# A change to a kernel

A Trainium2 kernel in raw Bass. Each change is traced through the code before it is run; then its result is given, and at the end why.

## The inputs

From the reference program:

~~~python
kernel_name = 'mk_metaformer_d1_conv_nhwc128_r4_95fa12'
_drawn_inputs = setup_inputs
def setup_inputs(seed: int=0):
    np.random.seed(seed)
    _w = jnp.asarray
    def _rec_inputs():
        import jax
        import jax.numpy as jnp
        _gk = jax.random.key(seed)
        x = -0.000125 + 0.9999 * jax.random.normal(jax.random.fold_in(_gk, 1), (16, 32, 32, 32), jnp.float32)
        return x
    x = _rec_inputs()
    def _L0_conv_setup():
        import jax, jax.numpy as jnp
        import numpy as np
        N, C, H, W = (16, 32, 32, 32)
        key = jax.random.key(seed)
        ks = jax.random.split(key, 11)
        u = lambda k, shape: jax.random.uniform(k, shape, jnp.float32, 0.1, 0.9)
        return {'x': jax.random.normal(ks[0], (N, C, H, W), jnp.float32), 'Wq': jax.random.normal(ks[1], (C, C), jnp.float32) / np.float32(np.sqrt(C)), 'Wk': jax.random.normal(ks[2], (C, C), jnp.float32) / np.float32(np.sqrt(C)), 'Wv': jax.random.normal(ks[3], (C, C), jnp.float32) / np.float32(np.sqrt(C)), 'rq': u(ks[4], (C, H, H)), 'rk': u(ks[5], (C, H, H)), 'rv': u(ks[6], (C, H, H)), 'Gq': u(ks[7], (1,)), 'Gk': u(ks[8], (1,)), 'Gv1': u(ks[9], (1,)), 'Gv2': u(ks[10], (1,))}
    _L0_conv_all = _L0_conv_setup()
    _L0_conv_in = {k: v for k, v in _L0_conv_all.items() if k in ('Wq', 'Wk', 'Wv', 'rq', 'rk', 'rv', 'Gq', 'Gk', 'Gv1', 'Gv2')}
    del _L0_conv_all
    def _L0_ffn_setup():
        import jax, jax.numpy as jnp
        import numpy as np
        BN_EPS = 1e-05
        key = jax.random.key(seed)
        k1, k2, k3 = jax.random.split(key, 3)
        B, T, I, H = (16, 512, 32, 32)
        x = jax.random.normal(k1, (B, T, I), dtype=jnp.float32)
        W = jax.random.normal(k2, (H, I), dtype=jnp.float32) * (1.0 / np.sqrt(I))
        V = jnp.linalg.qr(jax.random.normal(k3, (H, H), dtype=jnp.float32))[0]
        gamma = jnp.ones((H,), dtype=jnp.float32)
        beta = jnp.zeros((H,), dtype=jnp.float32)
        return {'x': x, 'W': W, 'V': V, 'gamma': gamma, 'beta': beta}
    _L0_ffn_all = _L0_ffn_setup()
    _L0_ffn_in = {k: v for k, v in _L0_ffn_all.items() if k in ('W', 'V', 'gamma', 'beta')}
    del _L0_ffn_all
    return {'x': x, 'L0_conv_Wq': _L0_conv_in['Wq'], 'L0_conv_Wk': _L0_conv_in['Wk'], 'L0_conv_Wv': _L0_conv_in['Wv'], 'L0_conv_rq': _L0_conv_in['rq'], 'L0_conv_rk': _L0_conv_in['rk'], 'L0_conv_rv': _L0_conv_in['rv'], 'L0_conv_Gq': _L0_conv_in['Gq'], 'L0_conv_Gk': _L0_conv_in['Gk'], 'L0_conv_Gv1': _L0_conv_in['Gv1'], 'L0_conv_Gv2': _L0_conv_in['Gv2'], 'L0_ffn_W': _L0_ffn_in['W'], 'L0_ffn_V': _L0_ffn_in['V'], 'L0_ffn_gamma': _L0_ffn_in['gamma'], 'L0_ffn_beta': _L0_ffn_in['beta']}
def setup_inputs(seed=0):
    import zlib
    import numpy as np
    out = dict(_drawn_inputs(seed))
    spreads = {'L0_ffn_gamma': (1.0, 0.6), 'L0_ffn_beta': (0.0, 0.456)}
    factors = {'L0_conv_rq': 3.801, 'L0_conv_rk': 6.431}
    for name, (base, spread) in spreads.items():
        noise = np.random.default_rng([zlib.crc32(name.encode()), seed]).standard_normal(out[name].shape)
        drawn = base * np.exp(spread * noise) if base else spread * noise
        out[name] = jnp.asarray(drawn.astype(out[name].dtype))
    for name, factor in factors.items():
        out[name] = (out[name] * factor).astype(out[name].dtype)
    return out
~~~

## The kernel

This version passes the check below. Parts that the changes do not touch are left out, as marked.

~~~python
from contextlib import ExitStack
import concourse.bass as bass
from concourse import mybir
P = 128
G = 4
Q = 4
C = 32
COLS = Q * C * C
IMG = C * C
BANK = 512
ROWS = 4
STREAMS = 4
SEG = C // STREAMS
GROUPS = SEG // ROWS
UNITS = 2 * Q
HALF = C // 2
PIECES4 = C // ROWS
CHUNKS = 4
RUN = 2
# ... lines 20 to 36 left out
def metaformer_kernel(nc, x, Wq, Wk, Wv, rq, rk, rv, Gq, Gk, Gv1, Gv2, W, V, gamma, beta, out):
    d = float(C) ** 0.5
    x_dram = x.rearrange("(q g) c i j -> q (g c) (i j)", g=G)
    out_dram = out.rearrange("(q g) c i j -> (g c) q (i j)", g=G)
    with ExitStack() as ctx:
        def sb(name, shape, dt=F32):
            return ctx.enter_context(nc.sbuf_tensor(name, shape, dt))
        def sem(name):
            return ctx.enter_context(nc.semaphore(name))
        spread4 = sb("spread4", [P, Q, G, IMG])
        xin = sb("xin", [P, Q, C, C])
        y_tile = sb("y_tile", [P, COLS])
        u_tile = sb("u_tile", [P, COLS])
        v_tile = sb("v_tile", [P, COLS])
        rel_tile = sb("rel_tile", [P, COLS])
        att_tile = sb("att_tile", [P, COLS])
# ... lines 53 to 61 left out
        v_t = v_tile[:, :].rearrange("p (j g c) -> p j g c", j=C, g=G)
        states = v_tile[:, :].rearrange("p (i q c) -> p i q c", i=C, q=Q)
        rel = rel_tile[:, :].rearrange("p (b g i j) -> p b g i j", b=2, g=G, i=HALF)
# ... lines 65 to 67 left out
        first_sums = att_tile[:, 0:Q * BANK].rearrange("p (q i j) -> p q i j", q=Q, i=HALF)
# ... lines 69 to 71 left out
        wx_q = att_tile[:, :].rearrange("p (i q c) -> p i q c", i=C, q=Q)
# ... lines 73 to 76 left out
        square = sb("square", [P, 2, IMG])
        stat = sb("stat", [P, 4, Q, C])
        soft = sb("soft", [P, 2, CHUNKS, C])
        stat2 = sb("stat2", [P, 4, UNITS, HALF])
        warm = sb("warm", [P, 2, STREAMS, Q, C + 1])
        wsmall = sb("wsmall", [P, 5, C])
        wturned = sb("wturned", [P, 3, C])
        m_fac = sb("m_fac", [P, C])
        w_bd = sb("w_bd", [P, 3, P])
        r_fac = sb("r_fac", [P, C, C])
        rv_t = sb("rv_t", [P, C, C])
        spread = sb("spread", [2 * C, P])
        gates = sb("gates", [P, 4])
        affine = sb("affine", [P, 2])
        average = sb("average", [P, G, C])
# ... lines 92 to 98 stand in the diff
        first_beta, first_shift = from_half[:, 0:1], from_half[:, 1:2]
        ln1_eps = sb("ln1_eps", [P, 1])
        ln2_eps = sb("ln2_eps", [P, 1])
        bn_eps = sb("bn_eps", [P, 1])
        table_load = sb("table_load", [P, 1])
        diff = square[:, :, :].rearrange("p b (k m) -> p (b k) m", k=2)
        agreed = sb("agreed", [P, 1])
        diffsum = sb("diffsum", [P, 1])
        repeat_flag = sb("repeat_flag", [1, 1], I32)
        ps = ctx.enter_context(nc.psum_tensor("ps", [P, 8, BANK], F32))
        names = """x_in0 x_in1 x_in2 x_in3 x_in4 wqk_in w_in r_in_s rv_in gates_in gates2_in affine_in zeros average_set
        spread_zero0 spread_zero1 spread_zero2 spread_zero3 y_in0 y_in1 y_in2 y_in3 att_in0 att_in1
        nought_set eps1_set eps2_set bn_eps_set ones_set blank_set turned wv_set w_spread
        m_product m_set w_set r_product r_ready rv_scaled rv_set
        ln_sum ln_mean ln_centred_dve ln_centred ln_squared ln_sum2 ln_std ln_rstd y_ready_dve y_ready_pool y_turned_act
# ... lines 114 to 120 stand in the diff
        f_marked f_start f_seeded f_preact f_state f_turned""".split()
        S = {n: sem(n) for n in names}
        block = ctx.enter_context(nc.Block())
        def bank(k):
            return ps[:, k, :]
        def group(g):
            return slice(C * g, C * (g + 1))
        SCORE_A, SCORE_B = 2, 0
        SIDE = [6, 7]
        R_BANK = 0
# ... lines 131 to 136 stand in the diff
                eng.wait_ge(S["y_ready_pool"], q)
            else:
                eng.wait_ge(S["y_ready_dve"], {0: 2, 3: 3}[q])
        def in_pairs(t):
            return t.rearrange("p (b jp i t) -> p b i jp t", b=2, i=HALF, t=RUN)
        def by_pairs(t):
            return t.rearrange("p i (jp t) -> p i jp t", t=RUN)
        def recip_of(n):
            return soft[:, 1, n // 2, HALF * (n % 2):HALF * (n % 2 + 1)].unsqueeze(2).unsqueeze(3).broadcast_to([P, HALF, C // RUN, RUN])
        def wait_weights(eng, n):
            eng.wait_ge(S["weights_dve" if n % 2 else "weights"], 2 * (n // 2 + 1))
        def unit(t, k):
# ... lines 149 to 154 stand in the diff
            q, row, k = LN_PARTS[n]
            eng.tensor_tensor(y[:, q, row:row + k, :], centred[:, q, row:row + k, :],
                              stat[:, 3, q, row:row + k].unsqueeze(2).broadcast_to([P, k, C]),
                              ALU.mult).then_inc(S[done], 1)
        def round_row(t):
            return (t - WARM) % SEG
        def side(t):
            return ((t - WARM) // SEG) % 2
        def state_out(t, r):
            if t >= WARM:
                return states[:, SEG * r + round_row(t), :, :]
# ... lines 166 to 177 left out
        def count(t, r):
            return STREAMS * t + order(t).index(r) + 1
        STORED = 16 * len(STORES) * STREAMS
        FINAL_SIDE = side(WARM - 1)
        WARM_BANK = 0
# ... lines 183 to 190 left out
        def rec_slot(t, r):
            k = round_row(t) % ROWS
            return ps[:, rec_bank(t, r), P * k:P * (k + 1)]
        def seed_place(n, r):
            t, k = SEEDS[n]
            row, at = SEG * r + round_row(t), round_row(t) % ROWS
            return (bank(rec_bank(t, r))[:, P * at:P * (at + k)],
                    wx[:, row:row + k, :].rearrange("p i m -> p (i m)"))
        WARM_BANK = rec_bank(1, order(1)[-1])
        ACT_SEEDED = [(0, order(1)[-1])]
        DVE_SEEDED = [(n, r) for n in range(len(SEEDS)) for r in order(SEEDS[n][0]) if (n, r) not in ACT_SEEDED]
        def wait_seeded(eng, n, r):
            if (n, r) in ACT_SEEDED:
                eng.wait_ge(S["seeded_act"], ACT_SEEDED.index((n, r)) + 1)
            else:
                eng.wait_ge(S["seeded"], DVE_SEEDED.index((n, r)) + 1)
        def added_on_dve(n, r):
            return (n, order(WARM).index(r)) in ON_DVE
        ADDS = [(n, r) for n in range(len(PIECES)) for r in order(WARM)]
        def wait_added(eng, n, r):
            for own in (True, False):
                before = [k for k, a in enumerate([a for a in ADDS if added_on_dve(*a) == own]) if a[1] == r and a[0] <= n]
                if before:
                    eng.wait_ge(S["added_dve"] if own else S["added_pool"], before[-1] + 1)
        @block.sync
        def _(sp):
# ... lines 217 to 220 left out
            def load_small(k, w, done):
                sp.dma_start(wsmall[:, k, :], bass.AP(w.tensor, 0, [[0, G], [C, C], [1, C]])).then_inc(S[done], 16)
            def load_gate(k, gate, done):
                sp.dma_start(gates[:, k:k + 1], bass.AP(gate.tensor, 0, [[0, P], [1, 1]])).then_inc(S[done], 16)
            def spread_y(q):
                sp.wait_ge(S["y_turned_act"], 2 * (q + 1))
                sp.wait_ge(S[f"spread_zero{q}"], 2 if q in (0, 3) else 1)
                for g in range(G):
                    sp.dma_start(spread4[group(g), q, g, :], turned_y[q][group(g), :]).then_inc(S[f"y_in{q}"], 16)
            def spread_att(n):
                wait_weights(sp, n)
                half, gs = n // 2, slice(2 * (n % 2), 2 * (n % 2) + 2)
                sp.wait_ge(S["score_b_high" if half else "score_a"], 1)
                sp.wait_ge(S["rel_product"], PIECES4 // 2 * (half + 1))
                for q in range(Q):
                    sp.dma_start(spread4[group(q), gs, q, BANK * half:BANK * (half + 1)],
                                 rel_tile[group(q), IMG * n:IMG * (n + 1)].rearrange("p (g k) -> p g k", g=2)
                                 ).then_inc(S[f"att_in{half}"], 16)
# ... lines 239 to 254 left out
            for k, a in enumerate((gamma, beta)):
                sp.dma_start(affine[:, k:k + 1], bass.AP(a.tensor, 0, [[0, G], [1, C], [1, 1]])).then_inc(S["affine_in"], 16)
# ... lines 257 to 260 left out
            for g in range(G):
# ... lines 262 to 282 left out
        def add_back(eng, row, k, r):
            rows = slice(SEG * r + row, SEG * r + row + k)
            at = P * (SEG * r + row)
            return eng.tensor_tensor(result[:, :, rows, :], back[:, at:at + P * k].rearrange("p (q i j) -> p q i j", q=Q, i=k),
                                     x2[:, :, rows, :], ALU.add)
        @block.gpsimd
        def _(pool):
# ... lines 290 to 294 left out
            def ln_centre(n):
                q = LN_PARTS[n][0]
                pool.wait_ge(S["ln_sum"], n + 1)
                nc.gpsimd.tensor_scalar(stat[:, 1, q, :], stat[:, 0, q, :], 1.0 / C, None, ALU.mult).then_inc(S["ln_mean"], 1)
                pool.wait_ge(S["ln_mean"], q)
                nc.gpsimd.tensor_tensor(centred[:, q, :, :], xin[:, q, :, :], stat[:, 1, q, :].unsqueeze(2).broadcast_to([P, C, C]),
                                        ALU.subtract).then_inc(S["ln_centred"], 1)
# ... lines 302 to 311 left out
            pool.wait_ge(S["zeros"], 1)
            pool.wait_ge(S["wv_set"], 1)
            for g in range(G):
                nc.gpsimd.tensor_copy(w_bd[group(g), :, group(g)], wturned[group(g), :, :]).then_inc(S["w_set"], 1)
            pool.wait_ge(S["w_set"], G)
            nc.gpsimd.memset(average[:, :, :], 0.0).then_inc(S["zeros"], 1)
            nc.gpsimd.memset(ln2_eps[:, :], LN2_EPS).then_inc(S["eps2_set"], 1)
            nc.gpsimd.memset(bn_eps[:, :], BN_EPS).then_inc(S["bn_eps_set"], 1)
            nc.gpsimd.memset(ones[:, :], 1.0).then_inc(S["ones_set"], 1)
            nc.gpsimd.memset(blank[:, :], 0.0).then_inc(S["blank_set"], 1)
            nc.gpsimd.memset(warm[:, :, :, :, :], 0.0).then_inc(S["warm_zero"], 1)
# ... lines 323 to 329 stand in the diff
                pool.wait_ge(S["score_max"], n + 1)
                nc.gpsimd.tensor_tensor(att_m[:, n, :, :], att_m[:, n, :, :],
                                        soft[:, 0, n, :].unsqueeze(2).broadcast_to([P, C, C]),
                                        ALU.subtract).then_inc(S["score_shifted"], 1)
            def weigh(n):
                pool.wait_ge(S["weight_recip"], n + 1)
                for g in range(2):
                    nc.gpsimd.tensor_tensor(turned_att[:, n, g, :, :, :], by_pairs(att[:, n, g, :, :]), recip_of(2 * n + g), ALU.mult
                                            ).then_inc(S["weights"], 1)
            shift_scores(0)
            shift_scores(1)
            weigh(0)
            shift_scores(2)
# ... lines 343 to 349 stand in the diff
                nc.gpsimd.tensor_scalar(stat2[:, 1, k, :], stat2[:, 0, k, :], 1.0 / C, None, ALU.mult).then_inc(S["t_mean"], 1)
                pool.wait_ge(S["t_mean"], k + 1)
                nc.gpsimd.tensor_tensor(unit(x2n, k), unit(x2, k), stat2[:, 1, k, :].unsqueeze(2).broadcast_to([P, HALF, C]),
                                        ALU.subtract).then_inc(S["t_centred"], 1)
            def scale(k):
                pool.wait_ge(S["t_rstd"], k + 1)
# ... lines 356 to 381 stand in the diff
                    add_back(nc.gpsimd, *PIECES[n], r).then_inc(S["added_pool"], 1)
        @block.scalar
        def _(act):
            act.wait_ge(S["nought_set"], 1)
            nc.scalar.copy(spread4[:, 1, :, :], nought[:, 0:1].unsqueeze(2).broadcast_to([P, G, IMG])
                           ).then_inc(S["spread_zero1"], 1)
            nc.scalar.preload_act_table(ACT.Sqrt)
            def ln_square(n):
                q, row, k = LN_PARTS[n]
                if n < 2:
                    act.wait_ge(S["ln_centred_dve"], n + 1)
# ... lines 393 to 398 left out
                nc.scalar.activation(square[:, n % 2, 0:C * k], centred[:, q, row:row + k, :].rearrange("p i j -> p (i j)"),
                                     ACT.Square).then_inc(S["ln_squared"], 1)
            def ln_std(n):
# ... lines 402 to 404 left out
                nc.scalar.activation(stat[:, 3, q, row:row + k], stat[:, 2, q, row:row + k], ACT.Sqrt,
                                     bias=ln1_eps[:, :], scale=1.0 / C).then_inc(S["ln_std"], 1)
            def spread_out(k, at):
                act.wait_ge(S["gates_in"], 32)
                act.wait_ge(S["wqk_in"], 32)
                nc.scalar.activation(spread[group(k), :].rearrange("p (g c) -> p g c", g=G),
                                     wsmall[group(k), at, :].unsqueeze(1).broadcast_to([C, G, C]), ACT.Identity,
                                     scale=gates[group(k), k:k + 1]).then_inc(S["w_spread"], 1)
            def u_half(q, k):
                act.wait_ge(S["u_product"], 2 * q + k + 1)
                nc.scalar.copy(u_tile[:, IMG * q + BANK * k:IMG * q + BANK * (k + 1)], bank(SIDE[k])).then_inc(S["u_half"], 1)
            def rel_out(n):
                rows = slice(ROWS * (n % 4), ROWS * (n % 4 + 1))
                act.wait_ge(S["rel_product"], n + 1)
                nc.scalar.copy(rel[:, n // 4, :, rows, :], side_bank(n).rearrange("p (i g j) -> p g i j", i=ROWS, g=G)
# ... lines 420 to 424 left out
            def value_out(n):
                act.wait_ge(S["value_product"], n - EARLY + 1)
                nc.scalar.copy(v_tile[:, BANK * n:BANK * (n + 1)], bank(n)).then_inc(S["value_ready"], 1)
            def turn_y(q):
# ... lines 429 to 431 left out
                if q == 3:
                    act.wait_ge(S["y_in0"], 16 * G)
                for b in range(2):
                    nc.scalar.copy(in_pairs(turned_y[q])[:, b], by_pairs(y[:, q, HALF * b:HALF * (b + 1), :])).then_inc(S["y_turned_act"], 1)
            ln_square(0)
            act.wait_ge(S["m_product"], 1)
            nc.scalar.mul(m_fac[:, :], ps[:, 1, 0:C], 1.0 / d).then_inc(S["m_set"], 1)
# ... lines 439 to 459 left out
            nc.scalar.mul(r_fac[:, :, :], ps[:, R_BANK:R_BANK + 2, :].rearrange("p b (h i) -> p i (b h)", i=C), 1.0 / d
# ... lines 461 to 465 left out
            act.wait_ge(S["y_in1"], 16 * G)
# ... lines 467 to 471 left out
            nc.scalar.activation(first_beta, ps[:, 3, 0:1], ACT.Identity, bias=affine[:, 1:2], scale=0.5).then_inc(S["first_beta"], 1)
            act.wait_ge(S["rv_in"], 16 * G)
            nc.scalar.mul(rv_s, rv_in.rearrange("p (h i) -> p i h", h=C), gates[:, 3:4]).then_inc(S["rv_scaled"], 1)
            nc.scalar.preload_act_table(ACT.Exp)
            for n in range(PIECES4):
                rel_out(n)
            score_exp(0)
            score_exp(1)
            value_out(4)
            value_out(5)
            value_out(6)
            value_out(7)
            score_exp(2)
            score_exp(3)
# ... lines 486 to 491 stand in the diff
            def t_square(k):
                act.wait_ge(S["t_centred"], k + 1)
                if k >= 2:
                    act.wait_ge(S["t_sum2"], k - 1)
                nc.scalar.activation(square[:, k % 2, 0:BANK].rearrange("p (i j) -> p i j", j=C),
                                     unit(x2n, k), ACT.Square).then_inc(S["t_squared"], 1)
            def t_std(k):
                act.wait_ge(S["t_sum2"], k + 1)
                act.wait_ge(S["eps2_set"], 1)
                nc.scalar.activation(stat2[:, 3, k, :], stat2[:, 2, k, :], ACT.Sqrt,
                                     bias=ln2_eps[:, :], scale=1.0 / C).then_inc(S["t_std"], 1)
# ... lines 503 to 512 stand in the diff
            t_std(0)
# ... lines 514 to 541 stand in the diff
                for m, r in ACT_SEEDED:
                    if m == n:
                        if rec_bank(SEEDS[n][0], r) == WARM_BANK:
                            act.wait_ge(S["warmed"], 1)
                        out, rows = seed_place(n, r)
                        nc.scalar.activation(out, rows, ACT.Identity, bias=shift, scale=scl
                                             ).then_inc(S["seeded_act"], 1)
            act.wait_ge(S["first_shift"], 1)
            act.wait_ge(S["warm_zero"], 1)
            for t in range(ROUNDS):
                for r in order(t):
                    if t == 0:
                        nc.scalar.activation(state_out(t, r), wx_q[:, SEG * r + round_row(t), :, :],
                                             ACT.Sigmoid, bias=first_shift, scale=scl).then_inc(S["state"], 1)
# ... lines 556 to 572 left out
        def _(dve):
            nc.vector.memset(spread4[:, 0, 0:2, :], 0.0).then_inc(S["spread_zero0"], 1)
            def ln_sum(n):
# ... lines 576 to 578 left out
                nc.vector.tensor_reduce(stat[:, 0, q, rows], xin[:, q, rows, :], AX_X, ALU.add).then_inc(S["ln_sum"], 1)
            def ln_centre(n):
# ... lines 581 to 583 left out
                nc.vector.scalar_tensor_tensor(out=centred[:, q, rows, :],
                                               in0=stat[:, 0, q, rows].unsqueeze(2).broadcast_to([P, k, C]), scalar=-1.0 / C,
                                               in1=xin[:, q, rows, :], op0=ALU.mult, op1=ALU.add).then_inc(S["ln_centred_dve"], 1)
            def ln_sum2(n):
                q, row, k = LN_PARTS[n]
                dve.wait_ge(S["ln_squared"], n + 1)
                nc.vector.tensor_reduce(stat[:, 2, q, row:row + k],
                                        square[:, n % 2, 0:C * k].rearrange("p (i j) -> p i j", j=C),
                                        AX_X, ALU.add).then_inc(S["ln_sum2"], 1)
# ... lines 593 to 622 left out
            def early_out(n):
                dve.wait_ge(S["early_product"], n + 1)
                nc.vector.tensor_copy(v_tile[:, BANK * n:BANK * (n + 1)], bank(EARLY_BANKS[n])).then_inc(S["early_ready"], 1)
# ... lines 626 to 629 left out
            def score_add(n):
                first = SCORE_A if n < 2 else SCORE_B
# ... lines 632 to 636 left out
                dve.wait_ge(S["rel_ready"], PIECES4 // 2 * (n // 2 + 1))
                gs = slice(2 * (n % 2), 2 * (n % 2) + 2)
                nc.vector.tensor_tensor(att[:, n, :, :, :],
                                        ps[:, first:first + 4, :].rearrange("p b (j g i) -> p g i (b j)", g=G, i=HALF)[:, gs],
                                        rel_x[:, n, :, :, :], ALU.add).then_inc(S["score_sum"], 1)
# ... lines 642 to 644 left out
            def weight_sum(n):
                dve.wait_ge(S["score_exp"], n + 1)
                nc.vector.tensor_reduce(soft[:, 1, n, :], att_m[:, n, :, :], AX_X, ALU.add).then_inc(S["weight_sum"], 1)
                dve.wait_ge(S["weight_sum"], n + 1)
                nc.vector.reciprocal(soft[:, 1, n, :], soft[:, 1, n, :]).then_inc(S["weight_recip"], 1)
            def relv_out(n):
                rows = slice(ROWS * n, ROWS * (n + 1))
                dve.wait_ge(S["relv_product"], n + 1)
                nc.vector.tensor_tensor(x2[:, :, rows, :], bank(4 + n % 4).rearrange("p (i q j) -> p q i j", i=ROWS, q=Q),
                                        xin[:, :, rows, :], ALU.add).then_inc(S["relv_ready"], 1)
            def weigh(n):
                dve.wait_ge(S["weight_recip"], n + 1)
                for g in range(2):
                    nc.vector.tensor_tensor(turned_att[:, n, g, :, :, :], by_pairs(att[:, n, g, :, :]), recip_of(2 * n + g), ALU.mult
# ... lines 659 to 662 left out
            score_max(1)
            weight_sum(0)
            weight_sum(1)
            weigh(1)
            score_add(2)
            score_max(2)
            score_add(3)
            score_max(3)
            weight_sum(2)
            weight_sum(3)
            weigh(3)
# ... lines 674 to 691 stand in the diff
                nc.vector.tensor_reduce(stat2[:, 2, k, :], square[:, k % 2, 0:BANK].rearrange("p (m j) -> p m j", j=C),
                                        AX_X, ALU.add).then_inc(S["t_sum2"], 1)
            def t_rstd(k):
                dve.wait_ge(S["t_std"], k + 1)
                nc.vector.reciprocal(stat2[:, 3, k, :], stat2[:, 3, k, :]).then_inc(S["t_rstd"], 1)
# ... lines 697 to 766 stand in the diff
            dve.wait_ge(S["bn_rstd"], 1)
            nc.vector.tensor_tensor(scl, std, affine[:, 0:1], ALU.mult).then_inc(S["bn_scale"], 1)
            dve.wait_ge(S["bn_scale"], 1)
            dve.wait_ge(S["bn_mean_s"], 1)
            dve.wait_ge(S["first_beta"], 1)
            nc.vector.scalar_tensor_tensor(out=first_shift, in0=scl, scalar=negmean, in1=first_beta, op0=ALU.mult,
                                           op1=ALU.add).then_inc(S["first_shift"], 1)
            nc.vector.scalar_tensor_tensor(out=shift, in0=scl, scalar=negmean, in1=affine[:, 1:2], op0=ALU.mult,
                                           op1=ALU.add).then_inc(S["bn_shift"], 1)
            dve.wait_ge(S["bn_shift"], 1)
            def seed(n, r):
                out, rows = seed_place(n, r)
                return nc.vector.tensor_scalar(out, rows, scl, shift, ALU.mult, ALU.add)
            def seeds(n):
                for r in [r for m, r in DVE_SEEDED if m == n]:
                    if n == 0 and rec_bank(1, r) == WARM_BANK:
# ... lines 783 to 786 left out
            def finish(n):
# ... lines 788 to 791 left out
                for r in order(WARM):
                    if added_on_dve(n, r):
                        dve.wait_ge(S["turned_back"], ADDS.index((n, r)) + 1)
# ... lines 795 to 800 left out
            nc.vector.tensor_tensor(diff[:, 0, :].rearrange("p (r q c) -> p r q c", r=STREAMS, q=Q),
                                    states[:, SEG - 1::SEG, :, :], warm[:, FINAL_SIDE, :, :, 1:C + 1],
                                    ALU.subtract).then_inc(S["diff_d"], 1)
            dve.wait_ge(S["diff_d"], 1)
            nc.vector.tensor_tensor_reduce(diff[:, 1, :], diff[:, 0, :], diff[:, 0, :], 1.0, 0.0,
                                           ALU.mult, ALU.add, diffsum[:, :]).then_inc(S["diff_sum"], 1)
# ... lines 807 to 809 left out
            nc.vector.tensor_scalar(repeat_flag[:, :], ps[0:1, 0, 0:1], float(P), None,
# ... lines 811 to 831 left out
        def _(pe):
            pe.wait_ge(S["wqk_in"], 32)
            for g in range(G):
                ins = nc.tensor.matmul(ps[group(g), 1, 0:C], wsmall[group(g), 3, :], wsmall[group(g), 4, :],
                                       start=True, stop=True)
            ins.then_inc(S["m_product"], 1)
            def keep_warm(k, n):
                for _ in range(n):
                    ins = nc.tensor.matmul(bank(k), xin[:, 0, 0:4, :].rearrange("p i j -> p (i j)"),
                                           xin[:, 0, 0:16, :].rearrange("p i j -> p (i j)"),
                                           start=True, stop=True)
                return ins
            def relative_factor():
                pe.wait_ge(S["w_spread"], 2)
                pe.wait_ge(S["r_in_s"], 16 * 2)
                for k in range(2):
                    ins = nc.tensor.matmul(bank(R_BANK + k), spread[:, :], r_in[:, BANK * k:BANK * (k + 1)],
                                           start=True, stop=True)
                ins.then_inc(S["r_product"], 1)
            def project_u(q):
                wait_y(pe, q)
                for k in range(2):
                    if q >= 1:
                        pe.wait_ge(S["u_half"], 2 * (q - 1) + k + 1)
                    for g in range(G):
                        p = group(g)
                        ins = nc.tensor.matmul(bank(SIDE[k])[p, :], m_fac[p, :],
                                               y_tile[p, IMG * q + BANK * k:IMG * q + BANK * (k + 1)],
                                               start=True, stop=True)
                    ins.then_inc(S["u_product"], 1)
            def score(half, j, q):
                first = SCORE_B if half else SCORE_A
                at = G * HALF * (j % 8)
                return nc.tensor.matmul(ps[group(q), first + j // 8, at:at + G * HALF].rearrange("p (g i) -> p g i", g=G),
                                        u[:, q, :, j], y_bd[:, q, :, half, j // RUN, :, j % RUN],
                                        start=True, stop=True)
            def scores(half, js):
                for j in js:
                    for q in range(Q):
                        ins = score(half, j, q)
                return ins
            def relative_scores(n):
                if n >= 2:
                    pe.wait_ge(S["rel_ready"], n - 1)
                for k in range(ROWS):
                    for q in range(Q):
                        ins = nc.tensor.matmul(side_bank(n)[group(q), P * k:P * (k + 1)].rearrange("p (g jp t) -> p g jp t", g=G, t=RUN),
                                               r_fac[:, ROWS * n + k, :], y_bd[:, q, :, n // 4, :, ROWS * (n % 4) + k, :],
                                               start=True, stop=True)
                ins.then_inc(S["rel_product"], 1)
            def project_values(n, at, done):
                for k in range(ROWS):
                    j = ROWS * n + k
                    for q in range(Q):
                        ins = nc.tensor.matmul(bank(at)[group(q), P * k:P * (k + 1)], y[:, q, :, j],
                                               w_bd[:, 0, :], start=True, stop=True)
                ins.then_inc(S[done], 1)
            def relative_values(n):
                half, row = n // 4, ROWS * (n % 4)
                if n < 4:
                    pe.wait_ge(S["value_ready"], n + 1)
                else:
                    pe.wait_ge(S["relv_ready"], n - 3)
                for k in range(ROWS):
                    for g in range(G):
                        ins = nc.tensor.matmul(bank(4 + n % 4)[group(g), P * k:P * (k + 1)].rearrange("p (q jp t) -> p q jp t", q=Q, t=RUN),
                                               rv_t[:, ROWS * n + k, :], att_bd[:, g, :, half, :, row + k, :],
                                               start=True, stop=True)
                ins.then_inc(S["relv_product"], 1)
            def weighted_sums(half):
                first = WSUM_BANK[half]
                for j in range(C):
                    if half and j % 8 == 0:
                        pe.wait_ge(S["relv_ready"], 5 + j // 8)
                    at = Q * HALF * (j % 8)
                    for g in range(G):
                        ins = nc.tensor.matmul(ps[group(g), first + j // 8, at:at + Q * HALF].rearrange("p (q i) -> p q i", q=Q),
                                               v_t[:, j, g, :], att_bd[:, g, :, half, j // RUN, :, j % RUN],
                                               start=True, stop=True)
                ins.then_inc(S["wsum_product"], 1)
# ... lines 912 to 918 stand in the diff
                                 start=True, stop=True).then_inc(S["wx_product"], 1)
            pe.wait_ge(S["x_in0"], 16)
            keep_warm(2, 4)
            pe.wait_ge(S["m_set"], 1)
            project_u(0)
            keep_warm(2, 2)
            project_u(1)
            relative_factor()
            keep_warm(2, 3)
            project_u(2)
            project_u(3)
            pe.wait_ge(S["w_set"], G)
            pe.wait_ge(S["ones_set"], 1)
            nc.tensor.matmul(ps[:, 3, 0:1], w_bd[:, 2, :], ones[:, :], start=True, stop=True).then_inc(S["half_product"], 1)
# ... lines 933 to 939 left out
            for q in range(Q):
                pe.wait_ge(S[f"y_in{q}"], 16 * G)
            scores(0, range(C)).then_inc(S["score_a"], 1)
            pe.wait_ge(S["early_ready"], EARLY)
            for n in range(PIECES4):
# ... lines 945 to 948 left out
            pe.wait_ge(S["rel_ready"], PIECES4)
            for n in range(EARLY, PIECES4):
# ... lines 951 to 953 left out
            for n in range(PIECES4 // 2):
                relative_values(n)
            pe.wait_ge(S["score_sum"], CHUNKS)
            weighted_sums(0)
            pe.wait_ge(S["att_in1"], 16 * Q * 2)
            for n in range(PIECES4 // 2, PIECES4):
                relative_values(n)
            weighted_sums(1)
            def blank_banks(ks):
                for k in ks:
# ... lines 964 to 975 stand in the diff
            project_wx(3)
            project_wx(4)
            project_wx(5)
            project_wx(6)
            project_wx(7)
# ... lines 981 to 992 stand in the diff
                    if t == 1 or SEED_OF[t] > SEED_OF[t - 1]:
                        wait_seeded(pe, SEED_OF[t], r)
                    source = (r - 1) % STREAMS if round_row(t) == 0 else r
                    pe.wait_ge(S["state"], count(t - 1, source))
                    nc.tensor.matmul(rec_slot(t, r), w_bd[:, 2, :], state_in(t, r), start=False, stop=True,
                                     skip_group_check=True).then_inc(S["preact"], 1)
            pe.wait_ge(S["agreed"], 1)
            nc.tensor.matmul(ps[0:1, 0, 0:1], agreed[:, :], ones[:, :], start=True, stop=True).then_inc(S["agree_count"], 1)
            pe.wait_ge(S["flag"], 1)
            repeat = pe.value_load(repeat_flag[0:1, 0:1], min_val=0, max_val=1)
            with pe.If(repeat == 1):
                nc.tensor.matmul(bank(0), w_bd[:, 2, :], wx[:, 0:ROWS, :].rearrange("p i m -> p (i m)"),
                                 start=True, stop=True).then_inc(S["f_marked"], 1)
                with pe.Fori(0, SEGMENTS - 1) as n:
                    pe.wait_ge(S["f_start"], n + 1)
                    for s in range(SEG):
                        for r in range(STREAMS):
# ... lines 1010 to 1013 left out
                            nc.tensor.matmul(rec_slot(WARM + s, r), w_bd[:, 2, :],
                                             start_state(FINAL_SIDE, r) if s == 0 else states[:, SEG * r + s - 1, :, :],
                                             start=False, stop=True, skip_group_check=True).then_inc(S["f_preact"], 1)
# ... lines 1017 to 1037 left out
~~~

## The check

Each version is built for the chip and then run in the instruction-level simulator with its race detector on. The run must end, and the outputs must be finite and agree with the reference within bounds. A version can fail by a data race, a semaphore race, a deadlock, NaN or inf, wrong values, a read of memory that it has not written, or a refusal by the build. The simulator fills memory that was never written with NaN and refuses most reads of bytes that still belong to an earlier tile. The race detector takes semaphore waits and drains, with what follows from them, as order. Queue order serves between TensorE's matmuls and transposes, except in the row-tile case below; on another engine it does not order a compute instruction's write after an earlier compute instruction's read, whatever the distance. It also counts as data races, when nothing orders them, two engines on one PSUM bank and 32-partition quadrant, reads included; two matmuls from different row tiles of one tiling mode into one bank and quadrant; and two Pool instructions in which different Q7 cores both read or both write the same 16 partitions, the cores being counted from each operand's start partition. A wait on an engine's compute instruction covers its earlier compute instructions. Most reads of SBUF or PSUM bytes last written under another tensor's name are refused, padding included.

## Change 1, to the kernel above

~~~diff
--- before.py
+++ after.py
@@ -92,7 +92,15 @@
         nought = sb("nought", [P, C])
         ones = sb("ones", [P, 1])
         blank = sb("blank", [P, BANK], BF16)
-        bn = sb("bn", [P, UNITS, 6])
+        bn = sb("bn", [P, UNITS - Q, 6])
+        sums = sb("sums", [P, 2, Q])
+        folded = sb("folded", [P, 2, 2])
+        folded2 = sb("folded2", [P, 2])
+        pivot = sb("pivot", [P, 3])
+        negpivot, off_first, off_first_sq = (pivot[:, n:n + 1] for n in range(3))
+        halves = sb("halves", [P, 2, 2])
+        off = sb("off", [P, 2])
+        off_sq = sb("off_sq", [P, 2])
         bnv = sb("bnv", [P, 8])
         std, scl, shift = (bnv[:, k:k + 1] for k in range(5, 8))
         from_half = sb("from_half", [P, 2])
@@ -114,7 +122,7 @@
         u_product u_half rel_product rel_ready score_a score_b_low score_b_high score_sum score_max score_shifted
         score_exp weight_sum weight_recip weights weights_dve wsum_product early_product early_ready value_product value_ready
         relv_product relv_ready first_sums x2_added x2_ready t_sum t_mean t_centred t_squared t_sum2 t_std t_rstd t_norm
-        t_turned wx_product wx_ready bn_part bn_group  bn_mean bn_mean_s bn_off bn_spread
+        t_turned wx_product wx_ready bn_pivot wx_squared bn_folded bn_folded2 bn_off_first bn_off_sq bn_first bn_part bn_group  bn_mean bn_mean_s bn_off bn_spread
         bn_var bn_std bn_rstd bn_scale bn_shift half_product first_beta first_shift seeded_act
         warm_zero warmed seeded preact state turned_back added_dve added_pool stored
         diff_d diff_sum agreed agree_count flag
@@ -131,6 +139,8 @@
         EARLY_BANKS = [0, 1, 6, 7]
         EARLY = len(EARLY_BANKS)
         WSUM_BANK = [0, 4]
+        SUMS_POOL = [2, 3]
+        SUMS_DVE = [k for k in range(UNITS) if k not in SUMS_POOL]
         WX_BANK = [2, 3]
         def wait_y(eng, q):
             if q in (1, 2):
@@ -149,6 +159,11 @@
             return t[:, k % Q, HALF * (k // Q):HALF * (k // Q + 1), :]
         def by_row(t, k):
             return t[:, HALF * (k // Q):HALF * (k // Q + 1), k % Q, :]
+        def wait_x2(eng, k):
+            if k in SUMS_POOL:
+                eng.wait_ge(S["x2_added"], SUMS_POOL.index(k) + 1)
+            else:
+                eng.wait_ge(S["x2_ready"], SUMS_DVE.index(k) + 1)
         def side_bank(n):
             return bank(SIDE[n % 2])
         def ln_scale(eng, n, done):
@@ -323,7 +338,7 @@
             pool.wait_ge(S["zeros"], 2)
             for k in range(1 - G, G):
                 nc.gpsimd.affine_select(out=average[:, :, :], in_=average[:, :, :], compare_op=ALU.not_equal,
-                                        fill=1.0 / G, base=C * k, pattern=[[-C, G], [-1, C]],
+                                        fill=0.5 / G, base=C * k, pattern=[[-C, G], [-1, C]],
                                         channel_multiplier=1).then_inc(S["average_set"], 1)
                 pool.wait_ge(S["average_set"], k + G)
             def shift_scores(n):
@@ -343,7 +358,7 @@
             shift_scores(3)
             weigh(2)
             def sums_add(k):
-                pool.wait_ge(S["first_sums"], k + 1)
+                pool.wait_ge(S["first_sums"], SUMS_POOL.index(k) + 1)
                 nc.gpsimd.tensor_tensor(unit(x2, k), first_sums[:, k, :, :], unit(x2, k), ALU.add).then_inc(S["x2_added"], 1)
             def centre(k):
                 pool.wait_ge(S["t_sum"], k + 1)
@@ -356,26 +371,37 @@
                 pool.wait_ge(S["t_squared"], k + 1)
                 nc.gpsimd.tensor_tensor(unit(x2n, k), unit(x2n, k), stat2[:, 3, k, :].unsqueeze(2).broadcast_to([P, HALF, C]),
                                         ALU.mult).then_inc(S["t_norm"], 1)
-            sums_add(0)
-            sums_add(1)
+            centre(0)
             sums_add(2)
-            centre(0)
+            centre(1)
             sums_add(3)
-            centre(1)
             centre(2)
+            centre(3)
             scale(0)
-            centre(3)
             scale(1)
             scale(2)
+            scale(3)
             centre(4)
-            scale(3)
             centre(5)
             centre(6)
+            centre(7)
             scale(4)
-            centre(7)
             scale(5)
             scale(6)
             scale(7)
+            pool.wait_ge(S["wx_squared"], Q)
+            pool.wait_ge(S["bn_pivot"], 1)
+            nc.gpsimd.tensor_tensor(folded[:, :, :], sums[:, :, 0:2], sums[:, :, 2:4], ALU.add).then_inc(S["bn_folded"], 1)
+            pool.wait_ge(S["bn_folded"], 1)
+            nc.gpsimd.tensor_tensor(folded2[:, :], folded[:, :, 0], folded[:, :, 1], ALU.add).then_inc(S["bn_folded2"], 1)
+            pool.wait_ge(S["bn_folded2"], 1)
+            nc.gpsimd.tensor_scalar(off_first, folded2[:, 0:1], 1.0 / (Q * BANK), negpivot, ALU.mult, ALU.add).then_inc(S["bn_off_first"], 1)
+            nc.gpsimd.tensor_scalar(halves[:, 0, 0:1], folded2[:, 0:1], 1.0 / (Q * BANK), None, ALU.mult).then_inc(S["bn_first"], 1)
+            pool.wait_ge(S["bn_off_first"], 1)
+            nc.gpsimd.tensor_tensor(off_first_sq, off_first, off_first, ALU.mult).then_inc(S["bn_off_sq"], 1)
+            pool.wait_ge(S["bn_off_sq"], 1)
+            nc.gpsimd.tensor_scalar(halves[:, 0, 1:2], folded2[:, 1:2], 1.0 / (Q * BANK), off_first_sq, ALU.mult, ALU.subtract
+                                    ).then_inc(S["bn_first"], 1)
             for n, r in ADDS:
                 if not added_on_dve(n, r):
                     pool.wait_ge(S["turned_back"], ADDS.index((n, r)) + 1)
@@ -486,6 +512,7 @@
             nc.scalar.preload_act_table(ACT.Sqrt)
             def sums_out(k):
                 act.wait_ge(S["wsum_product"], 1)
+                act.wait_ge(S["x2_ready"], Q - len(SUMS_POOL))
                 act.wait_ge(S["relv_ready"], 4)
                 nc.scalar.copy(first_sums[:, k, :, :], ps[:, 0:4, :].rearrange("p b (j q i) -> p q i (b j)", q=Q, i=HALF)[:, k]
                                ).then_inc(S["first_sums"], 1)
@@ -503,10 +530,19 @@
             def wx_out(k):
                 act.wait_ge(S["wx_product"], k + 1)
                 if k >= UNITS - 2:
-                    act.wait_ge(S["bn_part"], k + 1)
-                nc.scalar.copy(by_row(wx_q, k), bank(WX_BANK[k % 2]).rearrange("p (i c) -> p i c", c=C)).then_inc(S["wx_ready"], 1)
-            sums_out(0)
-            sums_out(1)
+                    act.wait_ge(S["bn_part"], k + 1 - Q)
+                if k < Q:
+                    nc.scalar.activation(by_row(wx_q, k), bank(WX_BANK[k % 2]).rearrange("p (i c) -> p i c", c=C), ACT.Copy,
+                                         accum_out=sums[:, 0, k:k + 1]).then_inc(S["wx_ready"], 1)
+                else:
+                    nc.scalar.copy(by_row(wx_q, k), bank(WX_BANK[k % 2]).rearrange("p (i c) -> p i c", c=C)
+                                   ).then_inc(S["wx_ready"], 1)
+            def bn_square(k):
+                act.wait_ge(S["bn_pivot"], 1)
+                if k >= 2:
+                    act.wait_ge(S["wx_squared"], k - 1)
+                nc.scalar.activation(square[:, k % 2, BANK:2 * BANK].rearrange("p (i c) -> p i c", c=C), by_row(wx_q, k),
+                                     ACT.Square, bias=negpivot, accum_out=sums[:, 1, k:k + 1]).then_inc(S["wx_squared"], 1)
             sums_out(2)
             sums_out(3)
             t_square(0)
@@ -514,28 +550,32 @@
             t_square(1)
             t_square(2)
             t_std(1)
+            t_square(3)
             t_std(2)
-            t_square(3)
             t_std(3)
             wx_out(0)
             t_square(4)
+            wx_out(1)
+            t_square(5)
             t_std(4)
-            t_square(5)
             t_square(6)
-            wx_out(1)
+            bn_square(0)
             t_std(5)
             t_square(7)
             wx_out(2)
+            bn_square(1)
             t_std(6)
             wx_out(3)
+            bn_square(2)
             t_std(7)
             wx_out(4)
+            bn_square(3)
             wx_out(5)
             wx_out(6)
             wx_out(7)
             act.wait_ge(S["bn_var"], 1)
             act.wait_ge(S["bn_eps_set"], 1)
-            nc.scalar.activation(std, ps[:, 7, 1:2], ACT.Sqrt, bias=bn_eps[:, :]).then_inc(S["bn_std"], 1)
+            nc.scalar.activation(std, ps[:, 6, 0:1], ACT.Sqrt, bias=bn_eps[:, :]).then_inc(S["bn_std"], 1)
             nc.scalar.activation(table_load[:, :], bn_eps[:, :], ACT.Sigmoid)
             act.wait_ge(S["bn_shift"], 1)
             def act_seeds(n):
@@ -674,18 +714,15 @@
             for n in range(PIECES4 // 2):
                 relv_out(n)
             def residual(k):
-                q = k % Q
-                dve.wait_ge(S["relv_ready"], PIECES4)
-                dve.wait_ge(S["wsum_product"], 2)
-                first = WSUM_BANK[1]
+                half, q = k // Q, k % Q
+                dve.wait_ge(S["relv_ready"], 4 * (half + 1))
+                dve.wait_ge(S["wsum_product"], half + 1)
+                first = WSUM_BANK[half]
                 nc.vector.tensor_tensor(unit(x2, k),
                                         ps[:, first:first + 4, :].rearrange("p b (j q i) -> p q i (b j)", q=Q, i=HALF)[:, q],
                                         unit(x2, k), ALU.add).then_inc(S["x2_ready"], 1)
             def t_sum(k):
-                if k < Q:
-                    dve.wait_ge(S["x2_added"], k + 1)
-                else:
-                    dve.wait_ge(S["x2_ready"], k + 1 - Q)
+                wait_x2(dve, k)
                 nc.vector.tensor_reduce(stat2[:, 0, k, :], unit(x2, k), AX_X, ALU.add).then_inc(S["t_sum"], 1)
             def t_sum2(k):
                 dve.wait_ge(S["t_squared"], k + 1)
@@ -697,70 +734,71 @@
             def t_turn(k):
                 dve.wait_ge(S["t_norm"], k + 1)
                 nc.vector.transpose(by_row(tokens, k), unit(x2n, k)).then_inc(S["t_turned"], 1)
+            def neg_mean(k):
+                dve.wait_ge(S["wx_ready"], k + 1)
+                nc.vector.tensor_scalar(negpivot, sums[:, 0, k:k + 1], -1.0 / BANK, None, ALU.mult).then_inc(S["bn_pivot"], 1)
             def bn_part(k):
                 if k < UNITS - 2:
                     dve.wait_ge(S["wx_ready"], k + 1)
-                    nc.vector.bn_stats(bn[:, k, :], by_row(wx_q, k)).then_inc(S["bn_part"], 1)
+                    nc.vector.bn_stats(bn[:, k - Q, :], by_row(wx_q, k)).then_inc(S["bn_part"], 1)
                 else:
                     dve.wait_ge(S["wx_product"], k + 1)
-                    nc.vector.bn_stats(bn[:, k, :], bank(WX_BANK[k % 2])).then_inc(S["bn_part"], 1)
+                    nc.vector.bn_stats(bn[:, k - Q, :], bank(WX_BANK[k % 2])).then_inc(S["bn_part"], 1)
+            residual(0)
+            residual(1)
+            t_sum(0)
             relv_out(4)
+            t_sum(1)
             relv_out(5)
-            t_sum(0)
-            relv_out(6)
-            t_sum(1)
-            relv_out(7)
             t_sum(2)
             t_sum2(0)
+            relv_out(6)
             t_sum(3)
+            relv_out(7)
+            t_sum2(1)
             t_rstd(0)
-            t_sum2(1)
-            t_turn(0)
             t_sum2(2)
             t_rstd(1)
+            t_sum2(3)
+            t_turn(0)
+            t_rstd(2)
+            t_turn(1)
             residual(4)
-            t_rstd(2)
+            t_rstd(3)
+            residual(5)
             t_sum(4)
-            t_sum2(3)
-            residual(5)
-            t_rstd(3)
+            residual(6)
             t_sum(5)
-            t_turn(1)
-            residual(6)
+            residual(7)
+            t_sum(6)
             t_sum2(4)
-            t_sum(6)
-            residual(7)
+            t_sum(7)
             t_rstd(4)
-            t_sum(7)
+            neg_mean(0)
             t_turn(2)
             t_sum2(5)
             t_turn(3)
+            t_sum2(6)
             t_turn(4)
             t_rstd(5)
-            t_sum2(6)
-            bn_part(0)
+            t_rstd(6)
             t_sum2(7)
-            bn_part(1)
-            t_rstd(6)
-            bn_part(2)
+            t_turn(5)
             t_rstd(7)
-            t_turn(5)
-            bn_part(3)
             t_turn(6)
             bn_part(4)
             t_turn(7)
             bn_part(5)
             bn_part(6)
             bn_part(7)
-            gmean, gvar, off, spr, negmean = (bnv[:, k:k + 1] for k in range(5))
-            dve.wait_ge(S["bn_part"], UNITS)
-            nc.vector.bn_aggr(bnv[:, 0:2], bn[:, :, :]).then_inc(S["bn_group"], 1)
+            negmean = bnv[:, 4:5]
+            dve.wait_ge(S["bn_part"], UNITS - Q)
+            nc.vector.bn_aggr(halves[:, 1, :], bn[:, :, :]).then_inc(S["bn_group"], 1)
             dve.wait_ge(S["bn_mean"], 1)
-            nc.vector.tensor_tensor(off, gmean, ps[:, 7, 0:1], ALU.subtract).then_inc(S["bn_off"], 1)
+            nc.vector.tensor_tensor(off[:, :], halves[:, :, 0], ps[:, 7, 0:1].broadcast_to([P, 2]), ALU.subtract).then_inc(S["bn_off"], 1)
             nc.vector.tensor_scalar(negmean, ps[:, 7, 0:1], -1.0, None, ALU.mult).then_inc(S["bn_mean_s"], 1)
             dve.wait_ge(S["bn_off"], 1)
-            nc.vector.scalar_tensor_tensor(out=spr, in0=off, scalar=off, in1=gvar, op0=ALU.mult,
-                                           op1=ALU.add).then_inc(S["bn_spread"], 1)
+            nc.vector.tensor_tensor(off_sq[:, :], off[:, :], off[:, :], ALU.mult).then_inc(S["bn_spread"], 1)
             dve.wait_ge(S["bn_std"], 1)
             dve.wait_ge(S["affine_in"], 32)
             nc.vector.reciprocal(std, std).then_inc(S["bn_rstd"], 1)
@@ -912,7 +950,7 @@
             def project_wx(k):
                 pe.wait_ge(S["t_turned"], k + 1)
                 if k < 2:
-                    pe.wait_ge(S["x2_added"], Q)
+                    wait_x2(pe, Q - 1)
                 else:
                     pe.wait_ge(S["wx_ready"], k - 1)
                 nc.tensor.matmul(bank(WX_BANK[k % 2]), w_bd[:, 1, :], by_row(tokens, k),
@@ -964,12 +1002,13 @@
                     ins = nc.tensor.matmul(bank(k), blank[:, 0:P], blank[:, :], start=True, stop=True)
                 return ins
             pe.wait_ge(S["blank_set"], 1)
-            pe.wait_ge(S["x2_added"], Q)
+            for n in range(Q):
+                wait_x2(pe, n)
             blank_banks([0, 1] + [WARM_BANK] * 8)
             project_wx(0)
             blank_banks([WARM_BANK] * 4)
             project_wx(1)
-            pe.wait_ge(S["x2_ready"], Q)
+            wait_x2(pe, UNITS - 1)
             blank_banks([4, 5, 6, 7] + [WARM_BANK] * 6)
             project_wx(2)
             blank_banks([WARM_BANK] * 2)
@@ -981,12 +1020,17 @@
             blank_banks([WARM_BANK] * 6)
             pe.wait_ge(S["bn_group"], 1)
             avg = average[:, :, :].rearrange("p g c -> p (g c)")
-            nc.tensor.matmul(ps[:, 7, 0:1], avg, bnv[:, 0:1], start=False, stop=True,
-                             skip_group_check=True).then_inc(S["bn_mean"], 1)
-            blank_banks([WARM_BANK] * 2)
+            pe.wait_ge(S["bn_first"], 2)
+            for h in range(2):
+                ins = nc.tensor.matmul(ps[:, 7, 0:1], avg, halves[:, h, 0:1], start=False, stop=True, skip_group_check=True)
+            ins.then_inc(S["bn_mean"], 1)
+            for h in range(2):
+                nc.tensor.matmul(ps[:, 6, 0:1], avg, halves[:, h, 1:2], start=False, stop=True, skip_group_check=True)
+            blank_banks([WARM_BANK])
             pe.wait_ge(S["bn_spread"], 1)
-            nc.tensor.matmul(ps[:, 7, 1:2], avg, bnv[:, 3:4], start=False, stop=True,
-                             skip_group_check=True).then_inc(S["bn_var"], 1)
+            for h in range(2):
+                ins = nc.tensor.matmul(ps[:, 6, 0:1], avg, off_sq[:, h:h + 1], start=False, stop=True, skip_group_check=True)
+            ins.then_inc(S["bn_var"], 1)
             blank_banks([WARM_BANK] * 8).then_inc(S["warmed"], 1)
             for t in range(1, ROUNDS):
                 for r in order(t):
~~~

### Trace

1. The hunks, in order.
- Tiles: `bn` shrinks to four slots. New are `sums` [P,2,Q], `folded`, `folded2`, `pivot` (three columns), `halves`, `off` and `off_sq`.
- Semaphores: bn_pivot, wx_squared, bn_folded, bn_folded2, bn_off_first, bn_off_sq and bn_first.
- `SUMS_POOL = [2, 3]`, so `SUMS_DVE` = [0,1,4,5,6,7]; `wait_x2` picks x2_added or x2_ready.
- `average` fill becomes 0.5/G.
- Pool: `sums_add` for 2 and 3 only, a reordered centre/scale list, and a statistics chain for the first half.
- ACT: `sums_out` waits x2_ready; `wx_out` gains `accum_out` for k<4; new `bn_square`; new order; std reads bank 6.
- DVE: `residual` serves both halves; `neg_mean`; `bn_part` for 4..7; new order.
- PE: waits through `wait_x2`; the mean goes in bank 7, the variance in bank 6.

2. Can `residual` and `sums_out` meet on banks 0-3? `residual(0)` and `residual(1)` read banks 0-3 after wsum_product 1 and raise x2_ready to 1 and 2. `sums_out(2)` has `act.wait_ge(S["x2_ready"], Q - len(SUMS_POOL))`, which is 2. DVE then moves to banks 4-7 with `relv_out(4)`. The wait closes it.

3. PE reuse of banks 0-3: `wait_x2(pe, n)` for n=0..3 gives x2_ready 1, 2 and x2_added 1, 2. x2_added 2 follows first_sums 2, so both ACT reads are done. Banks 4-7 are blanked after `wait_x2(pe, UNITS - 1)`, x2_ready 6, which is `residual(7)`. Closed.

4. `first_sums` shares columns 0-2047 of `att_tile` with units 0-3 of `wx_q`. `wx_out(0)` waits wx_product 1, and `project_wx(0)` waits x2_added 2, so Pool has finished reading `first_sums`. Closed.

5. Deadlock in the new order?
- DVE `t_sum(2)` needs `sums_add(2)`, which follows `centre(0)`, needing only t_sum 1.
- `t_turn(0)` needs `scale(0)`, after `centre(3)`, needing t_sum 4; this is issued before it.
- `t_sum2(4)` needs `t_square(4)`, after `wx_out(0)`, needing t_turned 1.
- ACT `bn_square(0)` needs `neg_mean(0)`, which needs `t_rstd(4)`; `t_std(4)` is issued before `bn_square(0)`.
- `t_rstd(6)` needs `t_std(6)`, after `wx_out(2)`, needing t_turned 3; `t_turn(2)` is before it.
- `t_rstd(7)` needs `t_std(7)` after `wx_out(3)`, t_turned 4.

No cycle is found.

6. Arithmetic: `off_first` = S/2048 − pivot, and the second `halves` column = Σ(x−pivot)²/2048 − off_first². That is the variance. `bn_aggr` gives mean and variance for units 4-7. A weight of 0.5/4 over two halves and four groups is the average, and the squared offsets are added in bank 6. Correct values.

7. Banks 6 and 7 were blanked with `start=True`, so their data are zero and their bits set; by the Trainium skill's PSUM page, matmuls without first_mm then add. DVE reads bank 7 after bn_mean while PE writes bank 6, a different bank. ACT reads bank 6 after bn_var. Closed.

8. `wx_out(6)` waits bn_part 3; DVE counts parts 4,5,6 as 1,2,3. `wx_out(7)` waits 4. The two readers of a bank stay ordered.

9. Pool chain: each read of `folded`, `folded2` and `off_first` has its own wait, and PE waits bn_first 2. `sums` is read after wx_squared 4, which covers the earlier ACT writes. Closed.

10. `bn_square(k)` reads `by_row(wx_q, k)`, written by ACT itself in `wx_out(k)`. Which wait orders that read after the write? Its own waits are `act.wait_ge(S["bn_pivot"], 1)` and, from k=2, wx_squared k−1. Neither is wx_ready k+1.
- k=0: bn_pivot follows `neg_mean(0)`, which waits wx_ready 1. Ordered.
- k=1: `wx_out(1)` precedes `t_square(5)`. `t_std(5)` waits t_sum2 6, which follows t_squared 6, hence `t_square(5)` and everything before it on ACT. `t_std(5)` is before `bn_square(1)`. Ordered indirectly.
- k=2: the queue is `wx_out(2)`, `bn_square(1)`, `t_std(6)`, `wx_out(3)`, `bn_square(2)`, with `t_square(7)` before `wx_out(2)`. `t_std(6)` waits t_sum2 7, which reaches `t_square(6)`, too early. `wx_out(3)` waits wx_product 4; `project_wx(3)` waited wx_ready 2, reaching only `wx_out(1)`. `bn_square(2)` waits wx_squared 1, reaching `bn_square(0)`. Nothing reaches wx_ready 3.
- k=3: between `wx_out(3)` and `bn_square(3)` stand `bn_square(2)` (wx_squared 1), `t_std(7)` (t_sum2 8, `t_square(7)`), `wx_out(4)` (wx_product 5, so wx_ready 3) and wx_squared 2. Nothing reaches wx_ready 4.

11. Does ACT queue order suffice? The stated check takes waits and drains as order and grants queue order to TensorE. The Trainium skill's Vector engine page says a same-engine read-after-write can be stale without a semaphore, and reports a stale ScalarE accumulator used as the next operand; it also says one intervening DVE op removes the staleness on the chip. Here instructions do intervene, so real values are probably right, but that is timing and not a wait. The added `wx_squared` wait shows the same-engine write-after-write on `square` being guarded by a semaphore; the read of `wx_q` has no such guard.

12. Remaining: `square` columns 512-1023 are rewritten for k=2 after wx_squared 1 and for k=3 after 2. `accum_out` columns are distinct per k. Those are ordered.

13. Weighing: bank sharing, counts, order and arithmetic hold. The one open access is the ACT read of unit 2 of `wx_q` in `bn_square(2)` after the ACT write in `wx_out(2)`, repeated for unit 3. It exists on every schedule, since no wait supplies the order. The forecast is a data race on `att_tile`; the doubt is whether the detector credits in-order distance for a read after a write.

Verdict before the run: it fails with a data race (chance of passing: 33 in 100).

### Result

The version failed with a data race.

~~~text
RaceCondition: Single-core race (core 0)
READ(att_tile) without proper synchronization with prior op WRITE(att_tile) which is Activation instruction #70, but this READ is only synchronized with Activation instructions through #67.
Prior Instruction I-498 : ACT Activation wait:S[wx_product]>=3 out=[dt.float32@att_tile_set+64:[[4096, 128], [128, 16], [1, 32]], dt.float32@sums_set+2:[[8, 128], [1, 1]]] in=[dt.float32@ps_set+1024:[[4096, 128], [1, 512]], 0, 1, 0] func=ActivationFunctionType.Copy  update:S[wx_ready]++1
Current Instruction I-508 : ACT Activation wait:S[wx_squared]>=1 out=[dt.float32@square_set+512:[[2048, 128], [1, 512]], dt.float32@sums_set+6:[[8, 128], [1, 1]]] in=[dt.float32@att_tile_set+64:[[4096, 128], [128, 16], [1, 32]], dt.float32@pivot_set:[[3, 128], [1, 1]], 1, 0] func=ActivationFunctionType.Square  update:S[wx_squared]++1
~~~

## Trying a fix

Step 10 found this fault at k=2. `wx_product>=3` belongs to the writer `wx_out(2)`, #70; `wx_squared>=1` belongs to the reader `bn_square(2)` and reaches only `bn_square(0)`, #67. A repair can wait for `wx_ready` k+1, which also covers unit 3.

~~~diff
--- before.py
+++ after.py
@@ -540,4 +540,5 @@
             def bn_square(k):
                 act.wait_ge(S["bn_pivot"], 1)
+                act.wait_ge(S["wx_ready"], k + 1)
                 if k >= 2:
                     act.wait_ge(S["wx_squared"], k - 1)
~~~

`wx_out(0)` to `wx_out(3)` raise `wx_ready` in order, each ahead of its `bn_square` on ACT, so counts 1 to 4 name exactly the writes read. The waits need only earlier ACT instructions and bring no cycle. Later increments are issued after the wait, so they do not race with it. The remaining doubt is a second fault behind the first, in an aliased tile that is not printed or in the new statistics, whose printed counts hold. Chance of passing: 86 in 100.

The patched version passed the check.

The pass confirms that the `wx_ready` waits supply the missing order for units 2 and 3 and that values agree; the patched version was not run on a chip. It cures the fault. For units 0 and 1 the wait adds nothing, since step 10 found them ordered already. It gives up only the overlap of `wx_out(k)` with the `bn_square(k)` that reads its output. The change stays whole. One reason given before the run was wrong: `wx_out(k+1)` is issued before the wait of `bn_square(k)`, so the next increment of `wx_ready` does not come after the wait. It is safe because it is ordered after the increments that the wait counted, which come from earlier instructions of ACT.

## Why change 1 failed

The deciding rule is the check's: waits and drains give order, and ACT queue position did not serve for this read after a write. Before the change, in the printed lines, DVE read units 0-3 for their statistics behind a `wx_ready` k+1 wait.

Chip harm is unclear: the Trainium skill's Vector engine page reports a stale read by the very next op for a ScalarE accumulator, while here three ACT instructions stand between the write and the read of units 2 and 3. The runs shown do not settle it.

The trace in hindsight. Step 10 decided it: it found that nothing reaches wx_ready 3 before `bn_square(2)`. Step 13's doubt, whether in-order distance counts for a read after a write on ACT, is settled against the kernel.

Step 10's same gap for unit 3 was not shown by a run, since the message stops at unit 2. Step 7 left out that `WARM_BANK`, blanked between the matmuls, comes from `rec_bank`, whose lines are left out; the patched version's pass shows that the values agree in the simulator.

To carry over. When a statistic moves onto the engine that produces its input, trace a wait from each unit's read back to that unit's own write, or to a later compute instruction of the engine that wrote it, or find an explicit drain between the two. Waits kept for the scratch buffer, or that cover the first units by chance, may reach only earlier instructions.
